# A change to a kernel

A Trainium2 kernel in raw Bass. Each change is traced through the code before it is run; then its result is given, and at the end why.

## The inputs

From the reference program:

~~~python
kernel_name = 'mk_lm_tower_d1_tok_ids768_r4_19dda6'
~~~

The reference program's inputs, by name, type and shape:

~~~text
x: int32 [8, 256]
L0_tok_embed_table: float32 [12565, 64]
L0_tok_proj_up: float32 [192, 64]
L0_attn_Wq: float32 [192, 192]
L0_attn_bq: float32 [192]
L0_attn_Wk: float32 [192, 192]
L0_attn_bk: float32 [192]
L0_attn_Wv: float32 [192, 192]
L0_attn_bv: float32 [192]
L0_ffn_Wg: float32 [192, 4]
L0_ffn_bg: float32 [4]
L0_ffn_We: float32 [4, 192, 4]
L0_ffn_be: float32 [4, 4]
L0_ffn_W1: float32 [4, 4, 192, 768]
L0_ffn_b1: float32 [4, 4, 768]
L0_ffn_W2: float32 [4, 4, 768, 192]
L0_ffn_b2: float32 [4, 4, 192]
L0_ffn_Wp: float32 [192, 192]
L0_ffn_bp: float32 [192]
L0_ffn_gamma: float32 [192]
L0_ffn_beta: float32 [192]
~~~

## The kernel

This version passes the check below. Parts that the changes do not touch are left out, as marked.

~~~python
from contextlib import ExitStack
import numpy as np
import concourse.bass as bass
from concourse import mybir
F32 = mybir.dt.float32
F16 = mybir.dt.float16
BF16 = mybir.dt.bfloat16
I32 = mybir.dt.int32
U32 = mybir.dt.uint32
ALU = mybir.AluOpType
ACT = mybir.ActivationFunctionType
AX = mybir.AxisListType
P = 128
EPS = 1e-5
def at_least(eng, sem, count):
    if isinstance(count, int) and count <= 0:
        return
    eng.wait_ge(sem, count)
def lm_tower(nc, x, table, proj, Wq, bq, Wk, bk, Wv, bv, Wg, bg, We, be, W1, b1, W2, b2, Wp, bp, gamma, beta, out):
    B, S = x.shape
    VOCAB, RANK = table.shape
    D = proj.shape[0]
    G, E = We.shape[0], We.shape[2]
    H = W1.shape[3]
    NT = B * S // P
    TOKENS = NT * P
    CB = S // P
    DR = D - P
    D1 = D + 1
    R1 = RANK + 1
    DL = D + 4 * (1 + G)
    EX = G * E
    K = 2
    HC = H // P
    C = 1 + G
    SLOTS = 4
    ROUNDS = -(-(K * TOKENS // P + EX - 1) // SLOTS)
    ST = ROUNDS * SLOTS
    STP = ST + 2 * SLOTS
    GROUP = 8
    OWN = 20
    LOWEST = -3.0e38
    LOAD1, LOAD2 = 48, 16
    DG = D // DR
    BUSY = 9
    LATE = 3
    EARLY = (B - LATE) * CB
    FULL = K * TOKENS // P // SLOTS
    AHEAD = (FULL + 1) * SLOTS - 1
    assert (CB, RANK, K) == (2, 64, 2) and HC * P == H and S == CB * P
    ROW = 2 * D
    HB = HC // 2
    x_rows = nc.dram_tensor("x_rows", [TOKENS, ROW], F32).ap()
    y_rows = nc.dram_tensor("y_rows", [K * TOKENS + SLOTS * P, D], F32).ap()
    with ExitStack() as ctx:
        def sb(name, shape, dt=F32):
            return ctx.enter_context(nc.sbuf_tensor(name, shape, dt))
        def sem(name):
            return ctx.enter_context(nc.semaphore(name))
        diff = sb("diff", [P, P])
        ident = sb("ident", [P, P])
        before = sb("before", [P, P], BF16)
# ... lines 63 to 76 left out
        PT = sb("PT", [P, CB, DL])
# ... lines 78 to 119 left out
        r4 = sb("r4", [P, NT * C])
        pmax = sb("pmax", [P, NT, C])
        lx_t, lg_t = (a[:, :, :].rearrange("p (i c) e -> p i c e", c=C) for a in (lx, lg))
        pg1 = sb("pg1", [P, NT, G])
        first = sb("first", [P, NT, C, 4])
        first_v = first[:, :, :, :].rearrange("p i c e -> p (i c) e")
        pmax_v = pmax[:, :, :].rearrange("p i c -> p (i c)")
# ... lines 127 to 129 left out
        second = sb("second", [P, NT, G])
        gmax2 = sb("gmax2", [P, NT])
# ... lines 132 to 134 left out
        wk = sb("wk", [P, K, NT])
# ... lines 136 to 153 left out
        tiles_used = sb("tiles_used", [1, 1], I32)
        steps_loaded = sb("steps_loaded", [1, 1], I32)
        place = sb("place", [P, NT, EX])
        placed = sb("placed", [P, K, NT, EX])
        slot_i = sb("slot_i", [P, K * NT], I32)
        slot_t = sb("slot_t", [P, 2, K * NT], I32)
        slot_p = sb("slot_p", [P, K * NT])
        inv = sb("inv", [P, 4, ST])
        token_of = sb("token_of", [P, STP], I32)
        dest_of = sb("dest_of", [P, ST], I32)
        mixw = sb("mixw", [P, NT, D + EX + 1])
        wsel = sb("wsel", [P, NT, EX])
        xg = [sb(f"xg{u}", [P, ROW]) for u in range(SLOTS)]
        xs = [sb(f"xs{u}", [P, DG, P]) for u in range(2)]
        W1_s = [sb(f"W1_s{u}", [P, DG, H // 2]) for u in range(SLOTS)]
        b1_s = [sb(f"b1_s{u}", [P, HC]) for u in range(SLOTS)]
        W2_s = [sb(f"W2_s{u}", [P, HC, D]) for u in range(SLOTS)]
        hT = [sb(f"hT{u}", [P, H]) for u in range(2)]
        yo = [sb(f"yo{u}", [P, D]) for u in range(SLOTS)]
        ys = sb("ys", [P, K, NT, D])
        room = ys[:, 0, :, :].rearrange("p i d -> p (i d)").bitcast(F16)
        hot_lane = room[:, 0:K * NT * P].rearrange("p (m l) -> p m l", l=P)
        hot_tile = room[:, K * NT * P:K * NT * (P + ST)].rearrange("p (m t) -> p m t", t=ST)
        stats_w = sb("stats_w", [P, 2, 8])
        ss3, ve3, sd3_s, rs3, tn3 = (sb(n, [P, NT]) for n in ("ss3", "ve3", "sd3_s", "rs3", "tn3"))
# ... lines 179 to 183 left out
        pA = [ctx.enter_context(nc.psum_tensor(f"pA{u}", [P, 1024], F32)) for u in range(2)]
        pX = [ctx.enter_context(nc.psum_tensor(f"pX{u}", [P, 512], F32)) for u in range(2)]
        pY = [ctx.enter_context(nc.psum_tensor(f"pY{u}", [P, 512], F32)) for u in range(2)]
        def units(v, j):
            return pA[v][:, 512 * (j // HB) + j % HB * P:512 * (j // HB) + (j % HB + 1) * P]
# ... lines 189 to 206 left out
        ps_tot = pX[1][:, 0:NT * EX].rearrange("p (e i) -> p e i", e=EX)
        ps_inv = pY[0][:, 0:ST]
        ps_expert_row = pY[1][0:1, 0:P]
        ps_experts = pY[1][0:1, 0:STP]
        def ps_y(i):
            banks = [pY[0], pY[1], pA[0][:, 0:512], pA[0][:, 512:1024], pA[1][:, 0:512], pA[1][:, 512:1024]]
            return banks[i // 2 % 6][:, i % 2 * D:(i % 2 + 1) * D]
        GROUPS = [(0, 4), (4, 8), (8, 12), (12, 14), (14, 16)]
        ROOT_AT = {hi + 4: (g, lo, hi) for g, (lo, hi) in enumerate(GROUPS)}
        ids_in = sem("ids_in")
        gathered = [sem(f"gathered{b}") for b in range(B)]
        proj_in, vkq_in, gate_in, tail_in, b2_in, b2p_in = (sem(n) for n in (
            "proj_in", "vkq_in", "gate_in", "tail_in", "b2_in", "b2p_in"))
        consts, idle_set, warm_set = sem("consts"), sem("idle_set"), sem("warm_set")
        dve_done = sem("dve_done")
# ... lines 222 to 241 left out
        hot, inv_mm, routed, pool_done, slots_known, ends_known, experts_known, proj_twice = (sem(n) for n in (
            "hot", "inv_mm", "routed", "pool_done", "slots_known", "ends_known", "experts_known", "proj_twice"))
        resid = sem("resid")
        pool_passed = sem("pool_passed")
        tok_in = [sem(f"tok_in{u}") for u in range(SLOTS)]
        w1_in = [sem(f"w1_in{u}") for u in range(SLOTS)]
        w2_in = [sem(f"w2_in{u}") for u in range(SLOTS)]
        sent = [sem(f"sent{u}") for u in range(SLOTS)]
        xs_mm, xs_ev, up_mm, gelu_done, down_mm, y_ev = (sem(n) for n in (
            "xs_mm", "xs_ev", "up_mm", "gelu_done", "down_mm", "y_ev"))
        w1_free, w2_free = sem("w1_free"), sem("w2_free")
        moe_done, y_half, pe_passed = sem("moe_done"), sem("y_half"), sem("pe_passed")
        ys_in = [sem(f"ys_in{b}") for b in range(B)]
        y1w, mix_done, mixT_mm, mixT_ev, proj_mm, fin_done, fin_out = (sem(n) for n in (
            "y1w", "mix_done", "mixT_mm", "mixT_ev", "proj_mm", "fin_done", "fin_out"))
        var3, sd3, squared, z_done, centred = (sem(n) for n in ("var3", "sd3", "squared", "z_done", "centred"))
        W1_e = W1.rearrange("g e d h -> (g e) d h")
        b1_e = b1.rearrange("g e h -> (g e) h")
        W2_e = W2.rearrange("g e (j p) d -> (g e) p j d", p=P)
        x_store = x_rows.rearrange("(p i) d -> p i d", i=NT)
        y_load = y_rows[0:K * TOKENS, :].rearrange("(k p i) d -> k p i d", k=K, i=NT)
        out_b = out.rearrange("b (p c) d -> b p c d", c=CB)
        STEPS = B + 3
        def stage(s, off):
            return 0 <= s - off < B
        def norms(s):
            return slice(0, 2 if stage(s, 3) else 1) if s < B else slice(3, 3 + LATE)
        def tiles_in_use(eng):
            eng.wait_ge(experts_known, 1)
            return eng.value_load(tiles_used[0:1, 0:1], min_val=FULL * SLOTS, max_val=ST)
        block = ctx.enter_context(nc.Block())
        @block.sync
        def _(sp):
# ... lines 275 to 296 left out
            for b in range(B):
                sp.wait_ge(x2_done, b + 1)
                rows = slice(CB * b, CB * b + CB)
                for twin in range(2):
                    sp.dma_start(x_store[:, rows, :].rearrange("p i (g n f) -> p i g n f", g=DG, n=2)[:, :, :, twin, :],
                                 x2[:, rows, :].rearrange("p i (g f) -> p i g f", g=DG)).then_inc(x2_out, 16)
            sp.wait_ge(b2p_ev, 1)
            sp.dma_start(Wp_r[DR:DR + EX, :], b2p[:, :]).then_inc(b2p_in, 16)
            sp.wait_ge(experts_known, 1)
            sp.wait_ge(runs_known, 1)
            def load_w1(e, u):
                for n in range(2):
                    sp.dma_start(W1_s[u][n * DR:(n + 1) * DR, :, :], W1_e[bass.ds(e, 1), :, n * H // 2:(n + 1) * H // 2].rearrange(
                        "a (g f) h -> (a f) g h", g=DG)).then_inc(w1_in[u], 16)
                with nc.allow_non_contiguous_dma(reason="one expert's bias in columns"):
                    sp.dma_start(b1_s[u][:, :], b1_e[bass.ds(e, 1), :].rearrange("a (j p) -> p (a j)", p=P)).then_inc(w1_in[u], 16)
            def load_w2(e, u):
                sp.dma_start(W2_s[u][:, :, :], W2_e[bass.ds(e, 1)].rearrange("a p j d -> (a p) j d")).then_inc(w2_in[u], 16)
            for t in range(SLOTS):
                if t > 1:
                    sp.wait_ge(pool_passed, t)
                e = sp.value_load(expert[0:1, bass.ds(t, 1)], min_val=0, max_val=EX - 1)
                load_w1(e, t)
                if t == 1:
                    sp.wait_ge(pool_passed, t)
                load_w2(e, t)
            def renew(t, v, free):
                new = sp.value_load(expert[0:1, bass.ds(t, 1)], min_val=0, max_val=EX - 1)
                old = sp.value_load(expert[0:1, bass.ds(t - SLOTS, 1)], min_val=0, max_val=EX - 1)
                sp.wait_ge(gelu_done, free)
                sp.sem_inc(w1_free, 1)
                with sp.If(new != old):
                    load_w1(new, v)
                    sp.wait_ge(down_mm, free)
                    sp.sem_inc(w2_free, 1)
                    load_w2(new, v)
                with sp.Else():
                    sp.sem_inc(w1_in[v], LOAD1)
                    sp.wait_ge(down_mm, free)
                    sp.sem_inc(w2_in[v], LOAD2)
            def body(t, u):
                renew(t + SLOTS - 1, (u + SLOTS - 1) % SLOTS, t)
# ... lines 339 to 352 left out
            for u in range(SLOTS):
                sp.wait_ge(sent[u], (used + (SLOTS - 1 - u)) // SLOTS * 16)
            sp.sem_inc(moe_done, 1)
            for b in range(B):
                sp.dma_start(ys[:, :, CB * b:CB * b + CB, :].rearrange("p k i d -> p k (i d)"),
                             y_load[:, :, CB * b:CB * b + CB, :].rearrange("k p i d -> p k (i d)")).then_inc(ys_in[b], 16)
            for b in range(B):
                sp.wait_ge(fin_done, b + 1)
                sp.dma_start(out_b[b], fin[:, CB * b:CB * b + CB, :]).then_inc(fin_out, 16)
            sp.wait_ge(fin_out, 16 * B)
        @block.gpsimd
        def _(pool):
# ... lines 365 to 368 left out
            for i in range(NT):
                pool.indirect_dma_start(emb[:, i, :], None, table, bass.IndirectOffsetOnAxis(
                    ap=ids[:, i:i + 1].bitcast(U32), axis=0)).then_inc(gathered[i // CB], 16)
            pool.iota(lane[:, :], [[1, P]], base=0, channel_multiplier=0, **iota).then_inc(consts, 1)
            pool.iota(rank4[:, :], [[-1, G]], base=G, channel_multiplier=0, **iota).then_inc(consts, 1)
            pool.iota(fill[:, :], [[-1, SLOTS - 1]], base=SLOTS - 1, channel_multiplier=0, **iota).then_inc(consts, 1)
            pool.iota(row_id[:, 0, :], [[1, NT]], base=1, channel_multiplier=NT, **iota).then_inc(consts, 1)
            pool.iota(row_id[:, 1, :], [[-1, NT]], base=-1, channel_multiplier=-NT, **iota).then_inc(consts, 1)
            pool.iota(dump[:, :, :], [[0, ROUNDS], [P, SLOTS]], base=K * TOKENS, channel_multiplier=1, **iota).then_inc(consts, 1)
            pool.memset(token_of[:, ST:STP], 0).then_inc(consts, 1)
            for i in range(NT):
                if i % CB == 0:
# ... lines 381 to 388 left out
            def linked(ins):
                steps[0] += 1
                ins.then_inc(pool_done, 1)
                pool.wait_ge(pool_done, steps[0])
# ... lines 393 to 400 left out
            while width:
                into = past[:, 0:width] if width > 1 else expert_f[:, :]
                linked(pool.tensor_tensor(into, past[:, 0:width], past[:, width:2 * width], ALU.add))
                width //= 2
            pool.tensor_scalar(expert_f[:, :], expert_f[:, :], float(EX - 1), None, ALU.min).then_inc(experts_counted, 1)
            pool.wait_ge(tokens_known, 1)
            pool.wait_ge(x2_out, 32 * B)
            def gather(t):
                u = t % SLOTS
                at_least(pool, xs_mm, t - SLOTS + 1)
                pool.indirect_dma_start(xg[u][:, :], None, x_rows, bass.IndirectOffsetOnAxis(
                    ap=token_of[:, t:t + 1].bitcast(U32), axis=0)).then_inc(tok_in[u], 16)
            def scatter(t):
                u = t % SLOTS
                pool.wait_ge(y_ev, t + 1)
                pool.indirect_dma_start(y_rows, bass.IndirectOffsetOnAxis(
                    ap=dest_of[:, t:t + 1].bitcast(U32), axis=0), yo[u][:, :], None).then_inc(sent[u], 16)
            for t in range(SLOTS):
                gather(t)
                pool.sem_inc(pool_passed, 1)
            pool.wait_ge(tail_in, 48)
            pool.wait_ge(x2_done, B)
            pool.wait_ge(routed, 1)
            used = tiles_in_use(pool)
            loaded = pool.value_load(steps_loaded[0:1, 0:1], min_val=AHEAD, max_val=ST)
            gather(SLOTS)
            gather(SLOTS + 1)
            for t in range(ST):
                ahead = t + SLOTS + 2
                if ahead < FULL * SLOTS + 2:
                    gather(ahead)
                elif ahead < ST + 2:
                    with pool.If(used > ahead - 2):
                        gather(ahead)
                if t < FULL * SLOTS:
                    scatter(t)
                else:
                    with pool.If(used > t):
                        scatter(t)
                if SLOTS <= t < SLOTS + NT:
                    pool.tensor_tensor(h2[:, t - SLOTS, :], h2[:, t - SLOTS, :], bet[:, :], ALU.add).then_inc(resid, 1)
            for u in range(SLOTS):
                pool.wait_ge(w2_in[u], (loaded + (SLOTS - 1 - u)) // SLOTS * LOAD2)
                pool.wait_ge(tok_in[u], (used + (SLOTS + 1 - u)) // SLOTS * 16)
        @block.scalar
        def _(act):
            def copy(dst, src, s=None):
                ins = nc.scalar.activation(dst, src, ACT.Copy)
                if s is not None:
                    ins.then_inc(s, 1)
            loads = [0]
            def load_table(function):
                loads[0] += 1
                nc.scalar.activation(idle[:, loads[0]:loads[0] + 1], idle[:, 0:1], function)
            def exponentials(lo, hi):
                act.wait_ge(lg_ready, 1 if lo == 0 else 2)
                nc.scalar.activation(lg[:, C * lo:C * hi, :], lx[:, C * lo:C * hi, :], ACT.Exp).then_inc(lg_exp, 1)
            act.wait_ge(projT_mm, 1)
            act.wait_ge(zeros, 1)
# ... lines 460 to 466 left out
            def low_turned(b):
                act.wait_ge(low_mm, b + 1)
                copy(lowT[:, b, :], ps_low, low_ev)
            def roots(s, count):
                act.wait_ge(var12, count)
                nc.scalar.activation(sd[:, norms(s), :], ve[:, norms(s), :], ACT.Sqrt).then_inc(sd12, 1)
            low_turned(0)
            for s in range(STEPS):
# ... lines 475 to 505 left out
                if s == 1:
# ... lines 507 to 510 left out
                    act.wait_ge(M1_mm, 1)
                    nc.scalar.activation(M1T[0:R1, :], ps_m1, ACT.Copy, scale=float(D) ** -0.5).then_inc(M1_ev, 1)
                    act.wait_ge(gates_mm, 1)
                    copy(M2[0:R1, D:DL], ps_M2g, M2_ev)
# ... lines 515 to 540 left out
            def body(t, u, loads):
                v = u % 2
                act.wait_ge(up_mm, t + 1)
                at_least(act, down_mm, t - 1)
                act.wait_ge(w1_in[u], loads)
                for j in range(HC):
                    ins = nc.scalar.activation(hT[v][:, j * P:(j + 1) * P], units(v, j), ACT.Gelu, bias=b1_s[u][:, j:j + 1])
                ins.then_inc(gelu_done, 1)
            for u in range(SLOTS):
                body(u, u, LOAD1)
            with act.Fori(1, FULL) as i:
                for u in range(SLOTS):
                    body(i * SLOTS + u, u, LOAD1 * (i + 1))
            used = tiles_in_use(act)
            with act.Fori(FULL, ROUNDS) as i:
                for u in range(SLOTS):
                    with act.If(used > i * SLOTS + u):
                        body(i * SLOTS + u, u, LOAD1 * (i + 1))
            load_table(ACT.Sqrt)
            def scaled(i):
                act.wait_ge(ys_in[i // CB], 16)
                nc.scalar.activation(ys[:, 0, i, :], ys[:, 0, i, :], ACT.Copy, scale=wk[:, 0, i:i + 1]).then_inc(y1w, 1)
            def turned_mix(j):
                act.wait_ge(mixT_mm, j + 1)
                at_least(act, proj_mm, j - 1)
                copy(mixT_m[:, j % 2, :], pX[j % 2][:, 0:P])
                copy(mixT_r[:, j % 2, :], pX[j % 2][0:DR + EX + 1, P:2 * P], mixT_ev)
            def square(i):
                act.wait_ge(proj_mm, i // 2 * 2 + 2)
                nc.scalar.activation(ys[:, 1, i, :], ps_y(i), ACT.Square, accum_out=ss3[:, i:i + 1]).then_inc(squared, 1)
            for i in range(NT + 5):
                if i in ROOT_AT:
                    g, lo, hi = ROOT_AT[i]
                    act.wait_ge(var3, g + 1)
                    nc.scalar.activation(sd3_s[:, lo:hi], ve3[:, lo:hi], ACT.Sqrt).then_inc(sd3, 1)
                if i < NT:
                    scaled(i)
                if 2 <= i < NT + 2:
                    turned_mix(i - 2)
                if 4 <= i < NT + 4:
                    square(i - 4)
        @block.vector
        def _(dve):
            made = [0]
            def link(ins):
                made[0] += 1
                ins.then_inc(dve_done, 1)
                dve.wait_ge(dve_done, made[0])
            nc.vector.memset(warm[:, :], 1.0).then_inc(warm_set, 1)
            for buffer in (PcT, PT, M1T, M2, lT, gram, gv, bb):
                ins = nc.vector.memset(buffer[:], 0.0)
            ins.then_inc(zeros, 1)
            nc.vector.memset(ones[:, :], 1.0)
            nc.vector.memset(carry[:, :, :], 1.0)
            nc.vector.memset(unit[:, :], 1.0)
            nc.vector.memset(idle[:, :], 1.0).then_inc(idle_set, 1)
            nc.vector.memset(mixw[:, :, D + EX:D + EX + 1], 1.0)
            nc.vector.memset(mean_w[:, :], 1.0 / D)
            link(nc.vector.memset(lh[:, :, :, RANK:R1], 1.0))
            nc.vector.memset(carry[:, :, 0:1], 0.0)
            dve.wait_ge(consts, 1)
            nc.vector.tensor_scalar(ident[:, :], diff[:, :], 0.0, None, ALU.is_equal).then_inc(masks, 1)
            dve.wait_ge(proj_in, 16)
            nc.vector.tensor_copy(proj_s[:, :, 1, :], proj_s[:, :, 0, :]).then_inc(proj_twice, 1)
            nc.vector.tensor_scalar(before[:, :], diff[:, :], 0.0, -1.0, ALU.is_gt, ALU.add).then_inc(masks, 1)
            dve.wait_ge(consts, 2)
            nc.vector.tensor_scalar(step_i[:, 1:2], step_i[:, 0:1], 2, None, ALU.arith_shift_right)
# ... lines 608 to 622 left out
            dve.wait_ge(vkq_in, 112)
            nc.vector.tensor_copy(vkqc[:, :, :, RANK:R1], vkq[:, :, :, D:D1]).then_inc(kq_bias, 1)
            def root_input(n, ready):
                nc.vector.tensor_scalar(ve[:, n, :], mv[:, n, :, 1], EPS, 0.25, ALU.add, ALU.mult).then_inc(ready, 1)
            def newton(n):
                link(nc.vector.tensor_tensor(tn[:, n, :], rs[:, n, :], ve[:, n, :], ALU.mult))
                return nc.vector.tensor_tensor(tn[:, n, :], tn[:, n, :], sd[:, n, :], ALU.add)
            def inverse_root(n, root, count):
                dve.wait_ge(root, count)
                link(nc.vector.reciprocal(rs[:, n, :], sd[:, n, :]))
                link(newton(n))
                link(nc.vector.reciprocal(rs[:, n, :], tn[:, n, :]))
            V = nc.vector
            def exponents(lo, hi, n):
                rows = slice(C * lo, C * hi)
                N = C * (hi - lo)
                lg_v = lg[:, rows, :].rearrange("p (i c) e -> p i (c e)", c=C)
                link(V.tensor_tensor(lg_v, raw[:, lo:hi, :], rs2[:, lo:hi].unsqueeze(2).to_broadcast([P, hi - lo, 4 * C]), ALU.mult))
                link(V.tensor_tensor(lg_v, lg_v, gate_b[:, :, :].rearrange("p c e -> p (c e)").unsqueeze(1).to_broadcast(
                    [P, hi - lo, 4 * C]), ALU.add))
                link(V.tensor_reduce(r4[:, rows], lg[:, rows, :], AX.X, ALU.max))
                V.tensor_tensor(lx[:, rows, :], lg[:, rows, :], r4[:, rows].unsqueeze(2).to_broadcast([P, N, 4]),
                                ALU.subtract).then_inc(lg_ready, 1)
            def top(chosen, best, prob, n, keys, kbest):
                link(V.tensor_reduce(best, prob, AX.X, ALU.max))
                link(V.tensor_tensor(chosen, prob, best.unsqueeze(2).to_broadcast([P, n, 4]), ALU.is_equal))
                link(V.tensor_tensor(keys, chosen, rank4[:, :].unsqueeze(1).to_broadcast([P, n, 4]), ALU.mult))
                link(V.tensor_reduce(kbest, keys, AX.X, ALU.max))
                return V.tensor_tensor(chosen, keys, kbest.unsqueeze(2).to_broadcast([P, n, 4]), ALU.is_equal)
            def pick(lo, hi):
                rows, tiles, n = slice(C * lo, C * hi), slice(lo, hi), hi - lo
                N = C * n
                dve.wait_ge(lg_ready, 1 if lo == 0 else 2)
                link(V.scalar_tensor_tensor(out=key[:, rows, :], in0=lx[:, rows, :], scalar=0.0,
                                            in1=rank4[:, :].unsqueeze(1).to_broadcast([P, N, 4]),
# ... lines 658 to 752 left out
            pairs = [P, SLOTS - 1, K * NT]
            def one_hots(hots, numbers, lo, hi):
                shape = [P, hi - lo, hots.shape[2]]
                return V.tensor_tensor(hots[:, lo:hi, :], lane[:, 0:shape[2]].unsqueeze(1).to_broadcast(shape),
                                       numbers[:, lo:hi].unsqueeze(2).to_broadcast(shape), ALU.is_equal)
            def hot_lanes(lo, hi):
                one_hots(hot_lane, slot_h, lo, hi).then_inc(hot, hi - lo)
            link(V.tensor_tensor(beyond[:, :, :], slot_p[:, :].unsqueeze(1).to_broadcast(pairs),
                                 run_end[:, :].unsqueeze(2).to_broadcast(pairs), ALU.is_ge))
# ... lines 762 to 764 left out
            dve.wait_ge(pos_step, 1)
            V.tensor_reduce(moved[:, :], beyond[:, :, :].rearrange("p k m -> p m k"), AX.X, ALU.add).then_inc(pos_step, 1)
            dve.wait_ge(pos_step, 2)
            V.scalar_tensor_tensor(out=step_h[:, :], in0=slot_p[:, :], scalar=float(SLOTS), in1=moved[:, :],
# ... lines 769 to 775 left out
            dve.wait_ge(hot_own, K * NT // GROUP)
            V.tensor_tensor(hot_tile[:, OWN:K * NT, :], hot_tile[:, OWN:K * NT, :],
                            row_id[:, :, :].rearrange("p k i -> p (k i)")[:, OWN:K * NT].unsqueeze(2).to_broadcast(
                                [P, K * NT - OWN, ST]), ALU.mult).then_inc(hot_late, 1)
            for lo in range(2 * GROUP, K * NT, GROUP // 2):
                hot_lanes(lo, lo + GROUP // 2)
            dve.wait_ge(inv_mm, 1)
            V.tensor_scalar(inv[:, 0, :], ps_inv, 0.0, float(TOKENS), ALU.is_lt, ALU.mult)
            link(V.tensor_scalar(inv[:, 1, :], ps_inv, -1.0, None, ALU.mult))
            link(V.tensor_tensor(inv[:, 1, :], inv[:, 1, :], ps_inv, ALU.max))
            V.tensor_scalar(token_of[:, 0:ST], inv[:, 1, :], -1.0, 0.0, ALU.add, ALU.max).then_inc(tokens_known, 1)
            V.tensor_scalar(inv[:, 2, :], inv[:, 1, :], 0.5, None, ALU.is_gt)
            link(V.tensor_tensor(inv[:, 3, :], inv[:, 1, :], inv[:, 0, :], ALU.add))
            spare = dump[:, :, :].rearrange("p a b -> p (a b)")
            link(V.scalar_tensor_tensor(out=inv[:, 3, :], in0=inv[:, 3, :], scalar=-1.0, in1=spare,
                                        op0=ALU.add, op1=ALU.subtract))
            link(V.tensor_tensor(inv[:, 3, :], inv[:, 3, :], inv[:, 2, :], ALU.mult))
            V.tensor_tensor(dest_of[:, :], inv[:, 3, :], spare, ALU.add).then_inc(routed, 1)
            def turned(t, v):
                dve.wait_ge(xs_mm, t + 1)
                at_least(dve, up_mm, t - 1)
                for n in range(2):
                    ins = V.tensor_copy(xs[v][:, :, n * DR:(n + 1) * DR], pX[n][:, 0:D].rearrange("p (g t) -> p g t", g=DG))
                ins.then_inc(xs_ev, 1)
            turned(0, 0)
            link(V.reciprocal(pmax_v, r4[:, :]))
            link(V.tensor_tensor(pg1[:, :, :], second[:, :, :], lg_t[:, :, 0, :], ALU.mult))
            link(V.tensor_reduce(gmax2[:, :], pg1[:, :, :], AX.X, ALU.add))
            link(V.tensor_tensor(gmax2[:, :], gmax2[:, :], pmax[:, :, 0], ALU.mult))
            for k, (group, gw) in enumerate(((first[:, :, 0, :], pmax[:, :, 0]), (second[:, :, :], gmax2[:, :]))):
                link(V.tensor_tensor(wg_[:, :, :], group, pmax[:, :, 1:C], ALU.mult))
                link(V.tensor_reduce(wk[:, k, :], wg_[:, :, :], AX.X, ALU.add))
                link(V.tensor_tensor(wk[:, k, :], wk[:, k, :], gw, ALU.mult))
            turned(1, 1)
            for k in range(K):
                V.tensor_tensor(placed[:, k, :, :], sel[:, k, :, :],
                                wk[:, k, :].unsqueeze(2).to_broadcast([P, NT, EX]), ALU.mult)
            link(V.tensor_copy(wsel[:, :, :], sel[:, 0, :, :]))
            link(V.tensor_tensor(mixw[:, :, D:D + EX], placed[:, 0, :, :], placed[:, 1, :, :], ALU.add))
            def body(t, u, i):
                v = u % 2
                turned(t + 2, v)
                dve.wait_ge(down_mm, t + 1)
                at_least(dve, sent[u], 16 * i)
                V.tensor_copy(yo[u][:, :], pY[0][:, 0:D]).then_inc(y_half, 1)
                dve.wait_ge(y_half, t + 1)
                V.tensor_tensor(yo[u][:, :], pY[1][:, 0:D], yo[u][:, :], ALU.add).then_inc(y_ev, 1)
            for u in range(SLOTS):
                body(u, u, 0)
            dve.wait_ge(b2p_in, 16)
            weights = ((0, Wp_m[:, :], slice(0, P)), (1, Wp_r[:, :], slice(0, DR + EX + 1)))
            for n, w, rows in weights:
                ins = V.bn_stats(stats_w[rows, n, 0:6], w)
            link(ins)
            for n, w, rows in weights:
                ins = V.bn_aggr(stats_w[rows, n, 6:8], stats_w[rows, n, 0:6])
            link(ins)
# ... lines 833 to 835 left out
            with dve.Fori(1, FULL) as i:
                for u in range(SLOTS):
                    body(i * SLOTS + u, u, i)
            used = tiles_in_use(dve)
            with dve.Fori(FULL, ROUNDS) as i:
                for u in range(SLOTS):
                    with dve.If(used > i * SLOTS + u):
                        body(i * SLOTS + u, u, i)
            dve.wait_ge(resid, NT)
            def mix(i):
                dve.wait_ge(y1w, i + 1)
                V.scalar_tensor_tensor(out=mixw[:, i, 0:D], in0=ys[:, 1, i, :], scalar=wk[:, 1, i:i + 1],
                                       in1=ys[:, 0, i, :], op0=ALU.mult, op1=ALU.add).then_inc(mix_done, 1)
            def scaled_down(i):
                dve.wait_ge(proj_mm, i + 1)
                V.scalar_tensor_tensor(out=fin[:, i, :], in0=ps_y(i), scalar=rs3[:, i:i + 1], in1=gam[:, :],
                                       op0=ALU.mult, op1=ALU.mult).then_inc(z_done, 1)
                if i % CB == CB - 1:
                    tiles = slice(i + 1 - CB, i + 1)
                    dve.wait_ge(z_done, i + 1)
                    V.tensor_tensor(fin[:, tiles, :], fin[:, tiles, :], h2[:, tiles, :], ALU.add).then_inc(fin_done, 1)
            pending = []
            for i in range(NT + 5):
                if i in ROOT_AT:
                    g, lo, hi = ROOT_AT[i]
                    dve.wait_ge(squared, hi)
                    V.tensor_scalar(ve3[:, lo:hi], ss3[:, lo:hi], 0.25 / D, 0.25 * EPS, ALU.mult, ALU.add).then_inc(var3, 1)
                if i < NT:
                    mix(i)
                for j in pending[0:2 if i >= NT else 1]:
                    scaled_down(j)
                pending = pending[2 if i >= NT else 1:]
                if i in ROOT_AT:
                    dve.wait_ge(sd3, g + 1)
                    link(V.reciprocal(rs3[:, lo:hi], sd3_s[:, lo:hi]))
                    link(V.tensor_tensor(tn3[:, lo:hi], rs3[:, lo:hi], ve3[:, lo:hi], ALU.mult))
                    link(V.tensor_tensor(tn3[:, lo:hi], tn3[:, lo:hi], sd3_s[:, lo:hi], ALU.add))
                    link(V.reciprocal(rs3[:, lo:hi], tn3[:, lo:hi]))
                    pending = pending + list(range(lo, hi))
            for j in pending:
                scaled_down(j)
        @block.tensor
        def _(pe):
            def two(out_ap, m_l, m_r, r_l, r_r):
                pe.matmul(out_ap, m_l, r_l, start=True, stop=False)
                return pe.matmul(out_ap, m_r, r_r, start=False, stop=True)
            def fill_idle(count, tile):
                for _ in range(count):
                    pe.matmul(pX[0][:, 0:P], tile, tile, start=True, stop=True)
            pe.wait_ge(warm_set, 1)
# ... lines 886 to 911 left out
            def halves(out_ap, lhsT, rhs):
                for c in range(2):
                    mm = pe.matmul(out_ap, lhsT(c), rhs(c), start=(c == 0), stop=(c == 1))
                return mm
# ... lines 916 to 931 left out
            def low_turn(b):
                pe.wait_ge(gathered[b], 16 * CB)
                at_least(pe, low_ev, b)
                pe.transpose(ps_low, emb[:, CB * b:CB * b + CB, :].rearrange("p c r -> p (c r)"),
                             ident[:, :]).then_inc(low_mm, 1)
# ... lines 937 to 1003 left out
            for m in range(K * NT):
                pe.wait_ge(hot, (m // (GROUP // 2) + 1) * (GROUP // 2) if m >= 2 * GROUP else (m // GROUP + 1) * GROUP)
                if m < OWN:
                    pe.wait_ge(hot_row, m // 4 + 1)
                else:
                    pe.wait_ge(hot_late, 1)
                mm = pe.matmul(ps_inv, hot_lane[:, m, :], hot_tile[:, m, :], start=(m == 0), stop=(m == K * NT - 1))
            mm.then_inc(inv_mm, 1)
            def keep_busy(scratch):
                for _ in range(BUSY):
                    pe.matmul(scratch, ident[:, :], ident[:, :], start=True, stop=True)
            keep_busy(pA[1][:, 0:P])
            half_rows = [slice(n * DR, (n + 1) * DR) for n in range(2)]
            def turn(t, u, loads):
                pe.wait_ge(tok_in[u], loads)
                at_least(pe, xs_ev, t)
                pe.sem_inc(pe_passed, 1)
                for g in range(DG):
                    for n, rows in enumerate(half_rows):
                        mm = pe.transpose(pX[n][:, g * DR:(g + 1) * DR], xg[u][rows, g * P:(g + 1) * P], ident[rows, rows])
                mm.then_inc(xs_mm, 1)
            def up(t, u, loads):
                v = u % 2
                pe.wait_ge(xs_ev, t + 1)
                pe.wait_ge(w1_in[u], loads)
                at_least(pe, gelu_done, t - 1)
                pe.sem_inc(pe_passed, 1)
                for g in range(DG):
                    for j in range(HB):
                        for n, rows in enumerate(half_rows):
                            mm = pe.matmul(units(v, n * HB + j), W1_s[u][rows, g, j * P:(j + 1) * P], xs[v][rows, g, :],
                                           start=(g == 0 and j == 0), stop=(g == DG - 1), skip_group_check=True)
                mm.then_inc(up_mm, 1)
            def down(t, u, loads):
                v = u % 2
                pe.wait_ge(w2_in[u], loads)
                pe.wait_ge(gelu_done, t + 1)
                at_least(pe, y_ev, t)
                pe.sem_inc(pe_passed, 1)
                for j in range(HC):
                    for n, rows in enumerate(half_rows):
                        mm = pe.matmul(pY[n][:, 0:D], hT[v][rows, j * P:(j + 1) * P], W2_s[u][rows, j, :],
                                       start=(j == 0), stop=(j == HC - 1))
                mm.then_inc(down_mm, 1)
# ... lines 1048 to 1050 left out
            def next_up(t, u, i):
                up(t + 1, (u + 1) % SLOTS, LOAD1 * (i + (2 if u == SLOTS - 1 else 1)))
            def next_turn(t, u, i):
                turn(t + 2, (u + 2) % SLOTS, 16 * (i + (2 if u >= SLOTS - 2 else 1)))
            def body(t, u, i):
                next_turn(t, u, i)
                next_up(t, u, i)
                down(t, u, LOAD2 * (i + 1))
            for u in range(SLOTS):
                body(u, u, 0)
            with pe.Fori(1, FULL) as i:
                for u in range(SLOTS):
                    body(i * SLOTS + u, u, i)
            used = tiles_in_use(pe)
            with pe.Fori(FULL, ROUNDS) as i:
                for u in range(SLOTS):
                    with pe.If(used > i * SLOTS + u):
                        next_turn(i * SLOTS + u, u, i)
                        with pe.If(used > i * SLOTS + u + 1):
                            next_up(i * SLOTS + u, u, i)
                        down(i * SLOTS + u, u, LOAD2 * (i + 1))
            pe.wait_ge(moe_done, 1)
            keep_busy(pA[1][:, 0:P])
            for i in range(NT + 1):
                if i < NT:
                    pe.wait_ge(mix_done, i + 1)
                    at_least(pe, mixT_ev, i - 1)
                    pe.transpose(pX[i % 2][:, 0:P], mixw[:, i, 0:P], ident[:, :])
                    pe.transpose(pX[i % 2][0:DR + EX + 1, P:2 * P], mixw[:, i, P:D + EX + 1], ident[:, :]).then_inc(mixT_mm, 1)
                if i >= 1:
                    j = i - 1
                    if j == 0:
                        pe.wait_ge(centred, 1)
                    pe.wait_ge(mixT_ev, j + 1)
                    at_least(pe, z_done, j // 2 * 2 - 10)
                    two(ps_y(j), mixT_m[:, j % 2, :], mixT_r[:, j % 2, :], Wp_m[:, :], Wp_r[:, :]).then_inc(proj_mm, 1)
_INS = ["x", "L0_tok_embed_table", "L0_tok_proj_up", "L0_attn_Wq", "L0_attn_bq", "L0_attn_Wk", "L0_attn_bk", "L0_attn_Wv",
        "L0_attn_bv", "L0_ffn_Wg", "L0_ffn_bg", "L0_ffn_We", "L0_ffn_be", "L0_ffn_W1", "L0_ffn_b1", "L0_ffn_W2",
        "L0_ffn_b2", "L0_ffn_Wp", "L0_ffn_bp", "L0_ffn_gamma", "L0_ffn_beta"]
def kernel(**inputs):
# ... lines 1091 to 1094 left out
    for name in _INS:
        a = np.ascontiguousarray(inputs[name])
        arrays[f"in_{name}_dram"] = a
        args.append(nc.dram_tensor(f"in_{name}_dram", a.shape, mybir.dt.from_np(a.dtype), kind="ExternalInput").ap())
    shape = (*inputs["x"].shape, inputs["L0_tok_proj_up"].shape[0])
    out = nc.dram_tensor("out_0_dram", shape, F32, kind="ExternalOutput").ap()
# ... lines 1101 to 1104 left out
~~~

## The check

Each version is built for the chip and then run in the instruction-level simulator with its race detector on. The run must end, and the outputs must be finite and agree with the reference within bounds. A version can fail by a data race, a semaphore race, a deadlock, NaN or inf, wrong values, a read of memory that it has not written, or a refusal by the build. The simulator fills memory that was never written with NaN and refuses most reads of bytes that still belong to an earlier tile.

## Change 1, to the kernel above

~~~diff
--- before.py
+++ after.py
@@ -52,6 +52,7 @@
     HB = HC // 2
     x_rows = nc.dram_tensor("x_rows", [TOKENS, ROW], F32).ap()
     y_rows = nc.dram_tensor("y_rows", [K * TOKENS + SLOTS * P, D], F32).ap()
+    w_rows = nc.dram_tensor("w_rows", [K * TOKENS, 1], F32).ap()
     with ExitStack() as ctx:
         def sb(name, shape, dt=F32):
             return ctx.enter_context(nc.sbuf_tensor(name, shape, dt))
@@ -161,6 +162,9 @@
         inv = sb("inv", [P, 4, ST])
         token_of = sb("token_of", [P, STP], I32)
         dest_of = sb("dest_of", [P, ST], I32)
+        weight_of = sb("weight_of", [P, ST], I32)
+        wt = sb("wt", [P, SLOTS])
+        root_eps = sb("root_eps", [P, 1])
         mixw = sb("mixw", [P, NT, D + EX + 1])
         wsel = sb("wsel", [P, NT, EX])
         xg = [sb(f"xg{u}", [P, ROW]) for u in range(SLOTS)]
@@ -212,7 +216,7 @@
             banks = [pY[0], pY[1], pA[0][:, 0:512], pA[0][:, 512:1024], pA[1][:, 0:512], pA[1][:, 512:1024]]
             return banks[i // 2 % 6][:, i % 2 * D:(i % 2 + 1) * D]
         GROUPS = [(0, 4), (4, 8), (8, 12), (12, 14), (14, 16)]
-        ROOT_AT = {hi + 4: (g, lo, hi) for g, (lo, hi) in enumerate(GROUPS)}
+        ROOT_AT = {hi + 2: (g, lo, hi) for g, (lo, hi) in enumerate(GROUPS)}
         ids_in = sem("ids_in")
         gathered = [sem(f"gathered{b}") for b in range(B)]
         proj_in, vkq_in, gate_in, tail_in, b2_in, b2p_in = (sem(n) for n in (
@@ -245,6 +249,8 @@
         pool_passed = sem("pool_passed")
         tok_in = [sem(f"tok_in{u}") for u in range(SLOTS)]
         w1_in = [sem(f"w1_in{u}") for u in range(SLOTS)]
+        wk_known, w_out = sem("wk_known"), sem("w_out")
+        wt_in = [sem(f"wt_in{u}") for u in range(SLOTS)]
         w2_in = [sem(f"w2_in{u}") for u in range(SLOTS)]
         sent = [sem(f"sent{u}") for u in range(SLOTS)]
         xs_mm, xs_ev, up_mm, gelu_done, down_mm, y_ev = (sem(n) for n in (
@@ -252,13 +258,14 @@
         w1_free, w2_free = sem("w1_free"), sem("w2_free")
         moe_done, y_half, pe_passed = sem("moe_done"), sem("y_half"), sem("pe_passed")
         ys_in = [sem(f"ys_in{b}") for b in range(B)]
-        y1w, mix_done, mixT_mm, mixT_ev, proj_mm, fin_done, fin_out = (sem(n) for n in (
-            "y1w", "mix_done", "mixT_mm", "mixT_ev", "proj_mm", "fin_done", "fin_out"))
+        mix_done, mixT_mm, mixT_ev, proj_mm, fin_done, fin_out = (sem(n) for n in (
+            "mix_done", "mixT_mm", "mixT_ev", "proj_mm", "fin_done", "fin_out"))
         var3, sd3, squared, z_done, centred = (sem(n) for n in ("var3", "sd3", "squared", "z_done", "centred"))
         W1_e = W1.rearrange("g e d h -> (g e) d h")
         b1_e = b1.rearrange("g e h -> (g e) h")
         W2_e = W2.rearrange("g e (j p) d -> (g e) p j d", p=P)
         x_store = x_rows.rearrange("(p i) d -> p i d", i=NT)
+        w_store = w_rows.rearrange("(k p i) o -> p k (i o)", k=K, i=NT)
         y_load = y_rows[0:K * TOKENS, :].rearrange("(k p i) d -> k p i d", k=K, i=NT)
         out_b = out.rearrange("b (p c) d -> b p c d", c=CB)
         STEPS = B + 3
@@ -320,6 +327,10 @@
                 if t == 1:
                     sp.wait_ge(pool_passed, t)
                 load_w2(e, t)
+                if t == SLOTS - 2:
+                    with nc.allow_non_contiguous_dma(reason="64-byte rows of weights"):
+                        sp.wait_ge(wk_known, 1)
+                        sp.dma_start(w_store, wk[:, :, :]).then_inc(w_out, 16)
             def renew(t, v, free):
                 new = sp.value_load(expert[0:1, bass.ds(t, 1)], min_val=0, max_val=EX - 1)
                 old = sp.value_load(expert[0:1, bass.ds(t - SLOTS, 1)], min_val=0, max_val=EX - 1)
@@ -423,7 +434,14 @@
             pool.wait_ge(routed, 1)
             used = tiles_in_use(pool)
             loaded = pool.value_load(steps_loaded[0:1, 0:1], min_val=AHEAD, max_val=ST)
+            def fetch_weight(t):
+                u = t % SLOTS
+                pool.indirect_dma_start(wt[:, u:u + 1], None, w_rows, bass.IndirectOffsetOnAxis(
+                    ap=weight_of[:, t:t + 1].bitcast(U32), axis=0)).then_inc(wt_in[u], 16)
             gather(SLOTS)
+            pool.wait_ge(w_out, 16)
+            for t in range(SLOTS):
+                fetch_weight(t)
             gather(SLOTS + 1)
             for t in range(ST):
                 ahead = t + SLOTS + 2
@@ -437,6 +455,11 @@
                 else:
                     with pool.If(used > t):
                         scatter(t)
+                if t + SLOTS < FULL * SLOTS:
+                    fetch_weight(t + SLOTS)
+                elif t + SLOTS < ST:
+                    with pool.If(used > t + SLOTS):
+                        fetch_weight(t + SLOTS)
                 if SLOTS <= t < SLOTS + NT:
                     pool.tensor_tensor(h2[:, t - SLOTS, :], h2[:, t - SLOTS, :], bet[:, :], ALU.add).then_inc(resid, 1)
             for u in range(SLOTS):
@@ -557,9 +580,6 @@
                     with act.If(used > i * SLOTS + u):
                         body(i * SLOTS + u, u, LOAD1 * (i + 1))
             load_table(ACT.Sqrt)
-            def scaled(i):
-                act.wait_ge(ys_in[i // CB], 16)
-                nc.scalar.activation(ys[:, 0, i, :], ys[:, 0, i, :], ACT.Copy, scale=wk[:, 0, i:i + 1]).then_inc(y1w, 1)
             def turned_mix(j):
                 act.wait_ge(mixT_mm, j + 1)
                 at_least(act, proj_mm, j - 1)
@@ -568,17 +588,16 @@
             def square(i):
                 act.wait_ge(proj_mm, i // 2 * 2 + 2)
                 nc.scalar.activation(ys[:, 1, i, :], ps_y(i), ACT.Square, accum_out=ss3[:, i:i + 1]).then_inc(squared, 1)
-            for i in range(NT + 5):
+            for i in range(NT + 3):
+                if i < NT:
+                    turned_mix(i)
                 if i in ROOT_AT:
                     g, lo, hi = ROOT_AT[i]
-                    act.wait_ge(var3, g + 1)
-                    nc.scalar.activation(sd3_s[:, lo:hi], ve3[:, lo:hi], ACT.Sqrt).then_inc(sd3, 1)
-                if i < NT:
-                    scaled(i)
+                    act.wait_ge(squared, hi)
+                    nc.scalar.activation(sd3_s[:, lo:hi], ss3[:, lo:hi], ACT.Sqrt, bias=root_eps[:, 0:1],
+                                         scale=0.25 / D).then_inc(sd3, 1)
                 if 2 <= i < NT + 2:
-                    turned_mix(i - 2)
-                if 4 <= i < NT + 4:
-                    square(i - 4)
+                    square(i - 2)
         @block.vector
         def _(dve):
             made = [0]
@@ -593,6 +612,7 @@
             nc.vector.memset(ones[:, :], 1.0)
             nc.vector.memset(carry[:, :, :], 1.0)
             nc.vector.memset(unit[:, :], 1.0)
+            nc.vector.memset(root_eps[:, :], 0.25 * EPS)
             nc.vector.memset(idle[:, :], 1.0).then_inc(idle_set, 1)
             nc.vector.memset(mixw[:, :, D + EX:D + EX + 1], 1.0)
             nc.vector.memset(mean_w[:, :], 1.0 / D)
@@ -779,6 +799,10 @@
                                 [P, K * NT - OWN, ST]), ALU.mult).then_inc(hot_late, 1)
             for lo in range(2 * GROUP, K * NT, GROUP // 2):
                 hot_lanes(lo, lo + GROUP // 2)
+            link(V.reciprocal(pmax_v, r4[:, :]))
+            link(V.tensor_tensor(pg1[:, :, :], second[:, :, :], lg_t[:, :, 0, :], ALU.mult))
+            link(V.tensor_reduce(gmax2[:, :], pg1[:, :, :], AX.X, ALU.add))
+            link(V.tensor_tensor(gmax2[:, :], gmax2[:, :], pmax[:, :, 0], ALU.mult))
             dve.wait_ge(inv_mm, 1)
             V.tensor_scalar(inv[:, 0, :], ps_inv, 0.0, float(TOKENS), ALU.is_lt, ALU.mult)
             link(V.tensor_scalar(inv[:, 1, :], ps_inv, -1.0, None, ALU.mult))
@@ -786,6 +810,7 @@
             V.tensor_scalar(token_of[:, 0:ST], inv[:, 1, :], -1.0, 0.0, ALU.add, ALU.max).then_inc(tokens_known, 1)
             V.tensor_scalar(inv[:, 2, :], inv[:, 1, :], 0.5, None, ALU.is_gt)
             link(V.tensor_tensor(inv[:, 3, :], inv[:, 1, :], inv[:, 0, :], ALU.add))
+            V.tensor_scalar(weight_of[:, :], inv[:, 3, :], -1.0, 0.0, ALU.add, ALU.max)
             spare = dump[:, :, :].rearrange("p a b -> p (a b)")
             link(V.scalar_tensor_tensor(out=inv[:, 3, :], in0=inv[:, 3, :], scalar=-1.0, in1=spare,
                                         op0=ALU.add, op1=ALU.subtract))
@@ -798,14 +823,11 @@
                     ins = V.tensor_copy(xs[v][:, :, n * DR:(n + 1) * DR], pX[n][:, 0:D].rearrange("p (g t) -> p g t", g=DG))
                 ins.then_inc(xs_ev, 1)
             turned(0, 0)
-            link(V.reciprocal(pmax_v, r4[:, :]))
-            link(V.tensor_tensor(pg1[:, :, :], second[:, :, :], lg_t[:, :, 0, :], ALU.mult))
-            link(V.tensor_reduce(gmax2[:, :], pg1[:, :, :], AX.X, ALU.add))
-            link(V.tensor_tensor(gmax2[:, :], gmax2[:, :], pmax[:, :, 0], ALU.mult))
             for k, (group, gw) in enumerate(((first[:, :, 0, :], pmax[:, :, 0]), (second[:, :, :], gmax2[:, :]))):
                 link(V.tensor_tensor(wg_[:, :, :], group, pmax[:, :, 1:C], ALU.mult))
                 link(V.tensor_reduce(wk[:, k, :], wg_[:, :, :], AX.X, ALU.add))
                 link(V.tensor_tensor(wk[:, k, :], wk[:, k, :], gw, ALU.mult))
+            dve.sem_inc(wk_known, 1)
             turned(1, 1)
             for k in range(K):
                 V.tensor_tensor(placed[:, k, :, :], sel[:, k, :, :],
@@ -817,9 +839,11 @@
                 turned(t + 2, v)
                 dve.wait_ge(down_mm, t + 1)
                 at_least(dve, sent[u], 16 * i)
-                V.tensor_copy(yo[u][:, :], pY[0][:, 0:D]).then_inc(y_half, 1)
+                dve.wait_ge(wt_in[u], 16 * (i + 1))
+                V.tensor_scalar(yo[u][:, :], pY[0][:, 0:D], wt[:, u:u + 1], None, ALU.mult).then_inc(y_half, 1)
                 dve.wait_ge(y_half, t + 1)
-                V.tensor_tensor(yo[u][:, :], pY[1][:, 0:D], yo[u][:, :], ALU.add).then_inc(y_ev, 1)
+                V.scalar_tensor_tensor(out=yo[u][:, :], in0=pY[1][:, 0:D], scalar=wt[:, u:u + 1], in1=yo[u][:, :],
+                                       op0=ALU.mult, op1=ALU.add).then_inc(y_ev, 1)
             for u in range(SLOTS):
                 body(u, u, 0)
             dve.wait_ge(b2p_in, 16)
@@ -842,10 +866,10 @@
                     with dve.If(used > i * SLOTS + u):
                         body(i * SLOTS + u, u, i)
             dve.wait_ge(resid, NT)
-            def mix(i):
-                dve.wait_ge(y1w, i + 1)
-                V.scalar_tensor_tensor(out=mixw[:, i, 0:D], in0=ys[:, 1, i, :], scalar=wk[:, 1, i:i + 1],
-                                       in1=ys[:, 0, i, :], op0=ALU.mult, op1=ALU.add).then_inc(mix_done, 1)
+            def mix(b):
+                tiles = slice(CB * b, CB * b + CB)
+                dve.wait_ge(ys_in[b], 16)
+                V.tensor_tensor(mixw[:, tiles, 0:D], ys[:, 0, tiles, :], ys[:, 1, tiles, :], ALU.add).then_inc(mix_done, CB)
             def scaled_down(i):
                 dve.wait_ge(proj_mm, i + 1)
                 V.scalar_tensor_tensor(out=fin[:, i, :], in0=ps_y(i), scalar=rs3[:, i:i + 1], in1=gam[:, :],
@@ -854,25 +878,30 @@
                     tiles = slice(i + 1 - CB, i + 1)
                     dve.wait_ge(z_done, i + 1)
                     V.tensor_tensor(fin[:, tiles, :], fin[:, tiles, :], h2[:, tiles, :], ALU.add).then_inc(fin_done, 1)
-            pending = []
-            for i in range(NT + 5):
-                if i in ROOT_AT:
-                    g, lo, hi = ROOT_AT[i]
-                    dve.wait_ge(squared, hi)
-                    V.tensor_scalar(ve3[:, lo:hi], ss3[:, lo:hi], 0.25 / D, 0.25 * EPS, ALU.mult, ALU.add).then_inc(var3, 1)
-                if i < NT:
-                    mix(i)
-                for j in pending[0:2 if i >= NT else 1]:
+            def roots_of(g, lo, hi, older):
+                tiles = slice(lo, hi)
+                dve.wait_ge(squared, hi)
+                link(V.tensor_scalar(ve3[:, tiles], ss3[:, tiles], 0.25 / D, 0.25 * EPS, ALU.mult, ALU.add))
+                for j in older[0:2]:
                     scaled_down(j)
-                pending = pending[2 if i >= NT else 1:]
-                if i in ROOT_AT:
-                    dve.wait_ge(sd3, g + 1)
-                    link(V.reciprocal(rs3[:, lo:hi], sd3_s[:, lo:hi]))
-                    link(V.tensor_tensor(tn3[:, lo:hi], rs3[:, lo:hi], ve3[:, lo:hi], ALU.mult))
-                    link(V.tensor_tensor(tn3[:, lo:hi], tn3[:, lo:hi], sd3_s[:, lo:hi], ALU.add))
-                    link(V.reciprocal(rs3[:, lo:hi], tn3[:, lo:hi]))
-                    pending = pending + list(range(lo, hi))
-            for j in pending:
+                dve.wait_ge(sd3, g + 1)
+                link(V.reciprocal(rs3[:, tiles], sd3_s[:, tiles]))
+                for j in older[2:3]:
+                    scaled_down(j)
+                link(V.tensor_tensor(tn3[:, tiles], rs3[:, tiles], ve3[:, tiles], ALU.mult))
+                for j in older[3:4]:
+                    scaled_down(j)
+                link(V.tensor_tensor(tn3[:, tiles], tn3[:, tiles], sd3_s[:, tiles], ALU.add))
+                link(V.reciprocal(rs3[:, tiles], tn3[:, tiles]))
+            mix(0)
+            mix(1)
+            older = range(0)
+            for g, (lo, hi) in enumerate(GROUPS):
+                for b in range(hi // CB, min(hi // CB + 2, B)) if hi <= 8 else ():
+                    mix(b)
+                roots_of(g, lo, hi, older)
+                older = range(lo, hi)
+            for j in older:
                 scaled_down(j)
         @block.tensor
         def _(pe):
@@ -1009,8 +1038,8 @@
                     pe.wait_ge(hot_late, 1)
                 mm = pe.matmul(ps_inv, hot_lane[:, m, :], hot_tile[:, m, :], start=(m == 0), stop=(m == K * NT - 1))
             mm.then_inc(inv_mm, 1)
-            def keep_busy(scratch):
-                for _ in range(BUSY):
+            def keep_busy(scratch, count=BUSY):
+                for _ in range(count):
                     pe.matmul(scratch, ident[:, :], ident[:, :], start=True, stop=True)
             keep_busy(pA[1][:, 0:P])
             half_rows = [slice(n * DR, (n + 1) * DR) for n in range(2)]
@@ -1069,8 +1098,9 @@
                         with pe.If(used > i * SLOTS + u + 1):
                             next_up(i * SLOTS + u, u, i)
                         down(i * SLOTS + u, u, LOAD2 * (i + 1))
-            pe.wait_ge(moe_done, 1)
-            keep_busy(pA[1][:, 0:P])
+                    with pe.Else():
+                        keep_busy(pA[1][:, 0:P], 2)
+            keep_busy(pA[1][:, 0:P], 3 * BUSY)
             for i in range(NT + 1):
                 if i < NT:
                     pe.wait_ge(mix_done, i + 1)
~~~

### Trace

**Step 1. The hunks in order.**
- DRAM `w_rows` [K*TOKENS, 1]; SBUF `weight_of` [P, ST] int32, `wt` [P, 4], `root_eps` [P, 1].
- `ROOT_AT` keys move from `hi + 4` to `hi + 2`.
- Semaphores `wk_known`, `w_out`, `wt_in[u]` added; `y1w` removed; `w_store` is a view of `w_rows`.
- sync: stores `wk` to `w_rows` at t == 2 of the first loads.
- gpsimd: `fetch_weight` gathers `wt[:, u]`, four before the loop, then one per trip.
- scalar: `scaled` removed; `turned_mix` and `square` shifted; the root reads `ss3` with `bias=root_eps`.
- vector: memset of `root_eps`; `pmax`/`gmax2` chain moved before `inv_mm`; `weight_of` written; `wk_known` raised; `yo` weighted by `wt`; `mix` takes a batch; the tail is rewritten with `roots_of`.
- tensor: `keep_busy` gets a count, is called in an `Else`, and the wait on `moe_done` goes.

**Step 2. The sizes.** `GROUPS` ends at 16 and `roots_of` and `ROOT_AT` cover all tiles, so NT = 16; CB = 2 by the assertion, so B = NT / CB = 8 and TOKENS = 2048. The lines `K * TOKENS // P` = 32 and `FULL` = 8 follow. The new SBUF is small: at most 192 + 16 + 4 bytes per partition with ST = 48 for EX = 16.

**Step 3. Are the row numbers in `weight_of` right?** `row_id` counts from 1 as p*16 + i, negative for k = 1. `inv[:, 3, :]` is its absolute value plus 2048 when negative, so subtracting 1 gives 0..4095; an empty lane gives -1, raised to 0 by `ALU.max`. `w_rows.rearrange("(k p i) o -> p k (i o)")` uses the same order. The write reads `inv[:, 3, :]` after a `link`. gpsimd reads `weight_of` after `pool.wait_ge(routed, 1)`, raised by a later vector instruction behind further links. The indices are in bounds.

**Step 4. Is `wk` complete when it is stored?** `dve.sem_inc(wk_known, 1)` is a sequencer increment and would not by itself show completion. The instruction before it is inside `link`, which waits for `dve_done`, so the last write of `wk` has finished. sync waits for `wk_known`, and gpsimd waits `w_out` at 16 before the first gather. Could this wait form a cycle? `wk_known` needs `turned(0, 0)`, hence `xs_mm` 1, hence gather(0), which precedes it on gpsimd. sync at t = 2 needs only `pool_passed` 2, already raised by the four gathers. No cycle.

**Step 5. Does `wt` get overwritten too soon?** fetch_weight(4) follows scatter(0), which waits `y_ev` 1; that is raised by the last vector read of `wt[:, 0]`. Tile 4 waits `wt_in[0]` at 32 and tile 0 at 16, with the second DMA issued only after the first was consumed, so the shared semaphore is unambiguous. In a middle trip, t = 20 fetches 24 after `y_ev` 21. At the end, t = 28 fetches 32 only under `used > 32`, matching `dve.If(used > t)`. Each instruction on `yo` has one PSUM input, with an fp32 [P, 1] scalar in SBUF.

**Step 6. The moved chain and `root_eps`.** The chain reads `r4`, `second`, `lg_t`; their writers are in left-out lines of `pick`, so their order cannot be traced here. `root_eps` is set in the vector engine's first instructions, before `idle_set` and everything scalar's tail depends on.

**Step 7. `keep_busy` on `pA[1]` without `moe_done`: does it collide with a Gelu read?** Each `down` waits `gelu_done` at t + 1. The `Else` runs only when t is at or past `used`, after the last `down`, and `next_up` is skipped there. No Gelu is then still reading `pA[1]`.

**Step 8. How many batches does the new vector tail mix?** `mix(b)` raises `mix_done` by CB = 2. First come `mix(0)` and `mix(1)`, giving 4. The loop line is `for b in range(hi // CB, min(hi // CB + 2, B)) if hi <= 8 else ():`.
- g = 0, hi = 4: range(2, 4), so mix(2), mix(3); total 8.
- g = 1, hi = 8: range(4, 6), so mix(4), mix(5); total 12.
- g = 2, hi = 12: the condition is false, so the range is empty.
- g = 3 and g = 4: empty likewise.

Batches 6 and 7 are never mixed. Is there another call of `mix`, or another increment of `mix_done`? The removed loop called it for each i < NT; the added code has only these calls, and no other printed line raises it. The ceiling is 12.

**Step 9. What waits above 12?** PE runs `for i in range(NT + 1)` with `pe.wait_ge(mix_done, i + 1)` for i < 16. Early trips: i = 0 needs 1, met by mix(0); i = 2 needs 3, met by mix(1). Middle: i = 7 needs 8, met by g = 0's mixes. At i = 11 it needs 12, met. At i = 12 it needs 13, which is never reached. PE stops before transposing tile 12, with `mixT_mm` at 12 and `proj_mm` at 11, since j = 10 was the last projection.

**Step 10. Do the earlier trips get that far, and can the vector engine escape?** For g = 0, scalar's square(3) comes at i = 5 after turned_mix(5), which needs `mix_done` 6 of 8; the root at i = 6 comes after turned_mix(6), which needs 7. For g = 1, the root is at i = 10 after turned_mix(10), needing 11 of 12. Both pass. For g = 2, `roots_of(2, 8, 12, ...)` opens with `dve.wait_ge(squared, 12)`. square(11) is at scalar's i = 13, behind turned_mix(12), which waits `mixT_mm` 13. Scalar therefore sticks at i = 12, having done squares to tile 9 (`squared` = 10, needing `proj_mm` 10, which is met). The vector engine waits for 12, scalar for `mixT_mm` 13, PE for `mix_done` 13. sync waits for `fin_done` that cannot all arrive. Nobody can move.

**Step 11. Remaining places.** `ROOT_AT` keys 6, 10, 14, 16, 18 fit `range(NT + 3)`, so the root indexing itself is sound. Reuse of bank 0 at j = 12 is guarded by `z_done` 2. Whether the builder accepts the one-element rows of the `w_rows` gather is something the Trainium skill does not say.

**Step 12. Weighing.** The weight path of steps 3 to 5 closes on its waits, and no race was found before the tail. The missing mix(6) and mix(7) hold on every schedule and for every input, because they are fixed by Python loops. The forecast is that the run stops with PE, scalar and vector waiting on one another at tile 12.

Verdict before the run: it deadlocks (chance of passing: 3 in 100).

### Result

The version deadlocked.

~~~text
DeadlockException: Deadlock detected!
simulate(): machine quiescent with 6 timeline(s) still parked — deadlock:
  The program has branches, so an instruction said to be still to come may never run.
  Core 0: PE is stuck at I-4414 (EventSemaphore, just before kernel.py:1108): mix_done (Sem228) is 12 and must be >= 13. Everything found on this core that adds to it has run; DVE I-3082 (TensorTensor, kernel.py:872) is the last in program order.
  Core 0: SP is stuck at I-916 (DMACopy, kernel.py:372): fin_done (Sem232) is 2 and must be >= 3. DVE I-3115 (TensorTensor, kernel.py:880) would add 1, but comes 4 instructions after I-3108, where DVE is stuck; 5 more instructions would add to it.
  Core 0: PL is stuck at I-4462 (EventSemaphore): barrier_Pool_Activation_PE_DVE_SP_gather (Sem96) is 0 and must be >= 4. SP I-4459 (Drain, just after kernel.py:372) would add 1, but comes 7 instructions after I-916, where SP is stuck; 3 more instructions would add to it.
  Core 0: ACT is stuck at I-2341 (EventSemaphore, just before kernel.py:471): mixT_mm (Sem229) is 12 and must be >= 13. PE I-4416 (Matmult, kernel.py:1109) would add 1, but comes 2 instructions after I-4414, where PE is stuck; 3 more instructions would add to it.
  Core 0: DVE is stuck at I-3108 (TensorScalarPtr, kernel.py:884): squared (Sem236) is 10 and must be >= 12. ACT I-2345 (Activation, kernel.py:590) would add 1, but comes 3 instructions after I-2341, where ACT is stuck; 5 more instructions would add to it.
~~~

## Trying a fix

Steps 8 to 10 found it: PE is stuck with mix_done at 12 of 13, ACT with mixT_mm at 12 of 13, DVE with squared at 10 of 12. A repair has to supply batches 6 and 7 before roots_of(2, 8, 12, ...); the bound `hi <= 8` is the place.

~~~diff
--- before.py
+++ after.py
@@ -898,5 +898,5 @@
             older = range(0)
             for g, (lo, hi) in enumerate(GROUPS):
-                for b in range(hi // CB, min(hi // CB + 2, B)) if hi <= 8 else ():
+                for b in range(hi // CB, min(hi // CB + 2, B)) if hi <= 12 else ():
                     mix(b)
                 roots_of(g, lo, hi, older)
~~~

With hi = 12 the range is 6 to 7, so every batch is mixed once and mix_done reaches 16; hi = 14 stays excluded, which avoids mixing batch 7 twice. PE's waits on z_done at 2 and 4 are met inside roots_of(1, 4, 8, ...). The remaining risk is a fault hidden by the deadlock: the weighted rows were never compared, and the last three root groups have not yet run. Chance of passing: 88 in 100.

The patched version passed the check.

The run confirms that every wait of the tail is now met, and that the weighted rows and the last three root groups give outputs within bounds; the patched version was not run on a chip. The patch cures the fault, since batches 6 and 7 are now computed and counted. The two added calls of `mix` bring only their own waits on `ys_in[6]` and `ys_in[7]`, and no part of the change is given up. No other printed place needs mending.

## Why change 1 failed

The deciding rule comes from the code: a wait above the sum of all increments never ends. Before the change, the removed loop called `mix(i)` for each i < NT, and each call raised `mix_done` by one, so the supply was 16 by construction. A chip would hang too (not run): the Trainium skill's page on debugging hangs names unsatisfiable semaphore waits as a cause.

The trace in hindsight. Step 8 decided it, with the ceiling of 12; steps 9 and 10 followed it to the stuck counts and hold.

Step 12 is false in "PE, scalar and vector waiting on one another": PE waits for an increment that no remaining instruction makes, so it is a missing increment, with ACT and DVE stalled behind it.

Step 6 is wrong to put every writer of `r4`, `second` and `lg_t` in left-out lines of `pick`: printed lines of `exponents` write `r4` and `lg`, and `exponentials` writes `lg`. The writer of `second` and any wait on `lg_exp` are not printed, so the order could still not be traced in full; the patched version keeps the moved chain and passes. Step 11's doubt about the one-element gather is settled for builder and simulator: the patched version keeps it. No second fault showed.

To carry over. When a per-tile loop that feeds a semaphore is rewritten as batches issued under a group condition, add up every increment over all groups and compare the sum with the consumer's last wait.
